# A change to a kernel

A Trainium2 kernel in raw Bass. Each change is traced through the code before it is run; then its result is given, and at the end why.

## The inputs

From the reference program:

~~~python
kernel_name = 'mk_flamingo_gated_d2_seqx_r8_ba0e2f'
~~~

The reference program's inputs, by name, type and shape:

~~~text
x: float32 [8, 56, 128]
ctx_1024: float32 [8, 1500, 128]
g_xattn: float32 [2]
g_ffn: float32 [2]
L0_ffn_w_q: float32 [128, 1024]
L0_ffn_keys: float32 [8, 32, 2, 64]
L0_ffn_w_down: float32 [8192, 128]
L0_ffn_w_up: float32 [8192, 128]
L1_xattn_Wq: float32 [128, 128]
L1_xattn_bq: float32 [128]
L1_xattn_Wk: float32 [128, 128]
L1_xattn_bk: float32 [128]
L1_xattn_Wv: float32 [128, 128]
L1_xattn_bv: float32 [128]
L1_xattn_Wo: float32 [128, 128]
L1_xattn_bo: float32 [128]
L1_ffn_W_router: float32 [128, 8]
L1_ffn_b_router: float32 [8]
L1_ffn_W1: float32 [8, 128, 512]
L1_ffn_b1: float32 [8, 512]
L1_ffn_W2: float32 [8, 512, 128]
L1_ffn_b2: float32 [8, 128]
~~~

## The kernel

This version passes the check below. Parts that the changes do not touch are left out, as marked.

~~~python
from contextlib import ExitStack
import concourse.bass as bass
from concourse import mybir
ALU = mybir.AluOpType
ACT = mybir.ActivationFunctionType
AX_X = mybir.AxisListType.X
F32 = mybir.dt.float32
BF16 = mybir.dt.bfloat16
F16 = mybir.dt.float16
I32 = mybir.dt.int32
U32 = mybir.dt.uint32
P = 128
BIG = 1.0e20
# ... lines 14 to 23 stand in the diff
    NS = NI // C
    assert NS * C == NI and NS < LB and D == P
    BS = LB * (NJ + NS - 2)
    assert NI <= 2048
    STEPS = NJ + NS - 1
    PADJ = NS - 1
    JW = NJ + PADJ
    SLOT = C + 1
    OFF = float(NS * SLOT + 1)
    NEVER = 4096.0
    assert 2 * LB * SLOT - OFF <= 2048
# ... lines 35 to 49 stand in the diff
    DH = D // NH
    HQ = NH * NJ
    NCH = -(-NI // P)
    VT, VTW = NH // 2, 2 * DH + 1
    VW = VT * VTW
    UNITS = NH // 2 * NPIECE
    PRODUCTS = ((0, 0), (1, 0), (2, 0), (0, 2), (0, 1), (1, 1))
    NPR = len(PRODUCTS) * 2 * DH
    KPIECE = 375
# ... lines 59 to 66 stand in the diff
    NE, F = W1.shape[0], W1.shape[2]
    FC = F // P
    TT = TOK // 4
    CUT = 3 * TT
    LN_COLS = ((0, TOK),) + 3 * ((0, CUT), (CUT, TOK))
    LN_BANK = (0, 0, 7, 0, 3, 0, 3)
    TILES = (range(3), range(3, 4))
    assert CUT % NJ == 0
    with ExitStack() as ctx:
        def sb(name, shape, dt=F32):
            return ctx.enter_context(nc.sbuf_tensor(name, shape, dt))
        def sem(name):
            return ctx.enter_context(nc.semaphore(name))
        banks = ctx.enter_context(nc.psum_tensor("banks", [P, 8, 512], F32))
        ps = [banks[:, i, :] for i in range(8)]
        ctxT = sb("ctxT", [P, NB * NI])
        N_DIST, N_NAT, N_JUMP, N_R = NB * BS + P, RING * NS * D, NJ * C, (STEPS + 1) * SLOT
        arena = sb("arena", [P, N_DIST + N_NAT + N_JUMP + N_R])
        o_nat, o_jump, o_R = N_DIST, N_DIST + N_NAT, N_DIST + N_NAT + N_JUMP
        dist = arena[0:C, 0:N_DIST]
        nat = arena[0:C, o_nat:o_jump].rearrange("c (r s d) -> c r s d", r=RING, s=NS)
        jump = arena[:, o_jump:o_R]
# ... lines 89 to 104 left out
        assert o_nv + N_B // 2 <= 10 * N_B
        gate = work[:, 10 * N_B:]
        taken = 0
        def later(rows, n, dt=F32):
            nonlocal taken
            words = n if dt == F32 else -(-n // 2)
            ap = work[0:rows, taken:taken + words]
            taken += words
# ... lines 113 to 123 stand in the diff
        G = 2 * DH
        meanw = sb("meanw", [P, P])
        ones = sb("ones", [P, P])
        blk = sb("blk", [P, P])
# ... lines 128 to 131 left out
        twice = sb("twice", [P, SLOT * 2])
        one16 = sb("one16", [P, P], F16)
        never16 = sb("never16", [P, P], F16)
        minusb = sb("minusb", [P, P], BF16)
        rowc2 = sb("rowc2", [C, NS])
        rowc21 = sb("rowc21", [C, NS])
        acc = sb("acc", [P, STEPS], F16)
        blk16 = sb("blk16", [P, P], F16)
# ... lines 140 to 142 left out
        hit_at = mring[:, NB * ZW:NB * ZW + 2 * SLOT]
        EB = work[0:C, 6 * N_B:6 * N_B + NB * ZW].rearrange("c (b j) -> c b j", b=NB)
        assert NB * ZW + 2 * SLOT <= 2 * N_B and NB * ZW <= 2 * N_B
        Pm = R[0:C, 0:2 * NS * 2 * NJ].rearrange("c (r s n) -> c r s n", r=2, s=NS)
        U = work[:, 8 * N_B:8 * N_B + NB // 2 * D].rearrange("p (t d) -> p t d", d=D)
        o_am = 8 * N_B + NB // 2 * D
# ... lines 149 to 152 left out
        x_tok = sb("x_tok", [TT, 4, D])
        xT = sb("xT", [P, TOK])
        xc = sb("xc", [P, TOK])
# ... lines 156 to 162 stand in the diff
        o_fold = N_R - 3 * FOLD
        wq_sb = R[:, o_fold:o_fold + FOLD]
        keyn = R[0:2 * NK, o_fold + FOLD:o_fold + 2 * FOLD].rearrange("k (c f) -> k c f", f=P)
# ... lines 166 to 168 left out
        kiota = later(TT, 2 * NHK * NK)
        mxs = sb("mxs", [TT, 4, 2 * NHK])
        ixs = sb("ixs", [TT, 4, 2 * NHK])
        score = sb("score", [TT, 4, NHK])
        idxf = sb("idxf", [TT, 4, NHK])
        idx = sb("idx", [TT, 4 * NHK], U32)
        hcol = sb("hcol", [TT, 4, NHK])
        gath = arena[0:TT, 0:4 * NHK * 2 * D].rearrange("p (t h d) -> p t h d", t=4, h=NHK)
# ... lines 177 to 216 left out
        W2s = arena[:, NE * F:2 * NE * F].rearrange("p (u d) -> p u d", d=D)
        assert 2 * NE * F <= N_DIST
        Wr = sb("Wr", [P, NE])
        brB = sb("brB", [TT, NE])
        b1s = sb("b1s", [P, NE * F // P])
        b2s = sb("b2s", [P, NE])
        eiota = sb("eiota", [TT, 4, NE])
        lg = later(TT, 6 * 4 * NE).rearrange("p (i n) -> p i n", i=6)
        rs = sb("rs", [TT, 8, 4])
        wparts = sb("wparts", [TT, 4, 3 * NE], BF16)
        wT = later(3 * NE, TOK, BF16)
        sele = prod[0:3 * NE, :].bitcast(BF16)[:, 0:NE * P].rearrange("p (e n) -> p e n", n=P)
        hT = arena[:, o_nat:o_nat + 4 * TOK].rearrange("p (r n) -> p r n", r=4)
# ... lines 230 to 244 stand in the diff
        s_std = sem("deviation_ready")
        s_xn = sem("normalized_ready")
# ... lines 247 to 258 stand in the diff
        s_dt = sem("distances_by_lane")
        s_dtc = sem("distances_by_lane_copied")
# ... lines 261 to 283 left out
        s_kd = [sem(f"key_parts_stored{r}") for r in range(KRING)]
# ... lines 285 to 343 left out
        s_hc = sem("hidden_copied")
        s_yu = sem("hidden_used")
# ... lines 346 to 371 stand in the diff
                sp.dma_start(key_parts[n // KPB, :, :, i:i + KPIECE].rearrange("x p i -> p x i"),
# ... lines 373 to 384 stand in the diff
            for a in range(2):
                for p in range(2):
                    sp.dma_start(keyn[NK * a:NK * (a + 1), 4 * p:4 * p + 4, 64 * a:64 * a + 64], kv[a, p]
                                 ).then_inc(s_keys, 16)
            sp.wait_ge(s_wz, 1)
            for dst, src in ((Wq_sb, Wq), (Wv_sb, Wv)):
                sp.dma_start(dst, src[:, :]).then_inc(s_w, 16)
            r = G
            for g in range(VT):
                q, half = 32 * (g % 4), g // 4
                sp.dma_start(WoAB[q:q + r, half, :], Wo[G * g:G * g + r, :]).then_inc(s_w, 16)
                sp.dma_start(bvAB[q:q + r, half:half + 1], bv[G * g:G * g + r].rearrange("(d a) -> d a", a=1)
                             ).then_inc(s_w, 16)
            sp.dma_start(Wr[:, :], W_router[:, :]).then_inc(s_w, 16)
            sp.dma_start(brB[:, :], bass.AP(tensor=b_router.tensor, offset=0, ap=[[0, TT], [1, NE]])
                         ).then_inc(s_w, 16)
            sp.dma_start(b2s[:, :], b2.rearrange("e d -> d e"), allow_slow_non_contiguous=True).then_inc(s_w, 16)
# ... lines 402 to 408 left out
            for r in range(KRING):
                sp.wait_ge(s_kd[r], 16 * len(range(r, NKP, KRING)))
            sp.wait_ge(s_vc, NCH // 4 * NB)
            for t in range(4):
                sp.wait_ge(s_gath[t], 16 * NHK)
            for b in range(2):
                load_key_parts(b)
            sp.wait_ge(s_otok, 4)
            load_key_parts(2)
            for b in range(3, NB):
                sp.wait_ge(s_s2, NCH * (b - 2))
                load_key_parts(b)
            sp.wait_ge(s_s2, NCH * (NB - NB % 3))
            sp.dma_start(W1s, W1.rearrange("e d f -> d e f")).then_inc(s_w12, 16)
            sp.dma_start(W2s, W2.rearrange("e (c p) d -> p (e c) d", p=P)).then_inc(s_w12, 16)
            sp.wait_ge(s_fc, 1)
            sp.dma_start(out.rearrange("b j d -> (b j) d").rearrange("(t p) d -> p t d", t=4),
                         x_tok[:, :, :]).then_inc(s_out, 16)
            sp.wait_ge(s_out, 16)
        @block.gpsimd
        def _(pool):
            n = 0
            def done(ins):
                nonlocal n
                n += 1
                ins.then_inc(s_pool, 1)
# ... lines 435 to 438 left out
            done(nc.gpsimd.iota(twice[:, :], [[1, 2 * SLOT]], base=-int(OFF), channel_multiplier=0,
                                allow_small_or_imprecise_dtypes=True))
            done(nc.gpsimd.iota(rowc2[:, :], [[2 * SLOT, NS]], base=2 - int(OFF), channel_multiplier=2,
                                allow_small_or_imprecise_dtypes=True))
            pool.wait_ge(s_pool, n)
            done(nc.gpsimd.affine_select(out=ident[:, :], in_=ident[:, :], compare_op=ALU.not_equal, fill=1.0,
# ... lines 445 to 447 left out
            bv_ = blk[:, :].rearrange("p (b s) -> p b s", s=LB)
            done(nc.gpsimd.affine_select(out=bv_, in_=bv_, compare_op=ALU.is_ge, fill=0.0,
                                         base=0, pattern=[[-LB, NB], [0, LB]], channel_multiplier=1))
            pool.wait_ge(s_pool, n)
# ... lines 452 to 466 stand in the diff
            done2 = lambda ins: ins.then_inc(s_t, 1)
            pool.wait_ge(s_lane32, 1)
# ... lines 469 to 472 left out
            done2(nc.gpsimd.tensor_scalar(mku[:, :], mk2[:, :], -1.0, 1.0, ALU.mult, ALU.add))
            done2(nc.gpsimd.memset(bvAB[:, :], 0.0))
            pool.wait_ge(s_uT, 2)
            for r in range(KRING):
                pool.wait_ge(s_kd[r], 16 * len(range(r, NKP, KRING)))
# ... lines 478 to 505 left out
            nc.gpsimd.memset(ctxT[NPR:P, 0:2 * KPW], 1.0 + 0x3F80 / 2.0 ** 23).then_inc(s_one, 1)
# ... lines 507 to 525 left out
            for b in range(NB - 1):
# ... lines 527 to 532 left out
                step(nc.gpsimd.tensor_tensor(nd[:, :, :].rearrange("p i (a q) -> p (i a) q", a=2),
                                             m4[:, :, 0, :], m4[:, :, 1, :], ALU.add))
                nc.gpsimd.tensor_tensor(half(1), half(1), mku[:, 0:1].broadcast_to([P, 2 * NJ]), ALU.add
                                        ).then_inc(s_ndm, 1)
                pool.wait_ge(s_rcp, b + 1)
                step(nc.gpsimd.tensor_tensor(half(0), half(0), half(1), ALU.mult))
                nc.gpsimd.tensor_tensor(OAB[:, :, b * NJ:(b + 1) * NJ], half(0).rearrange("p (a q) -> p a q", a=2),
                                        bvAB[:, :].unsqueeze(2).broadcast_to([P, 2, NJ]), ALU.add
                                        ).then_inc(s_ob, 1)
        @block.scalar
        def _(act):
            act.dma_start(g4[:, 0:2], bass.AP(tensor=g_xattn.tensor, offset=0, ap=[[0, P], [1, 2]])
                          ).then_inc(s_small, 16)
            act.dma_start(g4[:, 2:4], bass.AP(tensor=g_ffn.tensor, offset=0, ap=[[0, P], [1, 2]])
# ... lines 547 to 585 stand in the diff
                    act.wait_ge(s_scan, DT_STEPS * (q - 1))
                nc.scalar.activation(dts[:, (q % 2) * PIECE:(q % 2 + 1) * PIECE], ps[q % 2][:, 0:PIECE],
                                     ACT.Copy).then_inc(s_dtc, 1)
            def key_step(n):
                if n < NKP:
                    act.wait_ge(s_kp, n + 1)
                    if n >= KRING:
                        act.wait_ge(s_kd[n % KRING], 16 * (n // KRING))
                    nc.scalar.activation(kq[n % KRING][:, 0, :], ps[KBANKS[n % KRING]][:, 0:KPIECE], ACT.Identity,
                                         bias=cols[:, 1:2]).then_inc(s_kx[0], 1)
                for x in (1, 2):
                    m = n - x
                    if 0 <= m < NKP:
                        act.wait_ge(s_kr[x - 1], m + 1)
                        nc.scalar.activation(kq[m % KRING][:, x, :], ps[KBANKS[m % KRING]][:, 0:KPIECE], ACT.Identity,
                                             bias=cols[:, 1:2]).then_inc(s_kx[x], 1)
            def rise_signs(k):
                act.wait_ge(s_rise, k + 1)
# ... lines 604 to 622 stand in the diff
            for n in range(NKP, NKP + 2):
                key_step(n)
            def path_starts(g):
                for s in range(NS):
                    i = g * NS + s
# ... lines 628 to 632 left out
            def path_sums(g):
                act.wait_ge(s_ex, g + 1)
                for par in range(2):
                    nc.scalar.activation(U[64 * par:64 * par + NJ, g, :], ps[SUM_BANK[g]][64 * par:64 * par + NJ, 0:D],
                                         ACT.Copy).then_inc(s_u, 1)
# ... lines 638 to 642 left out
            nc.scalar.activation(keyT[:, :], ps[7], ACT.Copy).then_inc(s_foldc, 1)
# ... lines 644 to 648 left out
            nc.scalar.activation(fold[:, :], ps[1], ACT.Copy).then_inc(s_fold_sb, 1)
            path_sums(2)
            path_sums(3)
            def deviation(k):
                lo, hi = LN_COLS[k]
# ... lines 654 to 656 left out
            for part, tiles in enumerate(TILES):
# ... lines 658 to 660 left out
                nc.scalar.activation(x_tok[:, t0:t1, :], ps[4 + part][0:TT, t0 * D:t1 * D].rearrange(
                    "p (t d) -> p t d", d=D), ACT.Copy).then_inc(s_xnc, 1)
# ... lines 663 to 686 left out
            def maxima_rows(b):
                act.wait_ge(s_nmt, b + 1)
                nc.scalar.activation(QP[NPR:NPR + 3, :, b, :], maxrows[b % 2], ACT.Copy).then_inc(s_nmc, 1)
# ... lines 690 to 742 left out
            nc.scalar.activation(wT, ps[2].bitcast(BF16)[0:3 * NE, 0:TOK], ACT.Copy).then_inc(s_wtc, 1)
            for e in range(NE):
# ... lines 745 to 749 left out
                nc.scalar.activation(wBs[:, e % 2, :], ps[3 + e % 2][:, 0:TOK], ACT.Copy).then_inc(s_wbc, 1)
# ... lines 751 to 754 left out
            nc.scalar.activation(x_tok[:, :, :], ps[1][0:TT, :].rearrange("p (t d) -> p t d", d=D), ACT.Copy
                                 ).then_inc(s_fc, 1)
        @block.vector
        def _(ve):
            n = 0
            def link(ins):
                nonlocal n
                n += 1
                ins.then_inc(s_dve, 1)
# ... lines 764 to 770 stand in the diff
            nc.vector.memset(dist[:, NB * BS:NB * BS + P], BIG)
            link(nc.vector.memset(gate[:, :], 0.0))
            nc.vector.memset(pad0[:, :], 0.0).then_inc(s_const, 1)
            ve.wait_ge(s_pool, 6)
            link(nc.vector.tensor_scalar(lane_i[:, :], pidx[:, :], LB - 1, None, ALU.bitwise_and))
            nc.vector.tensor_scalar(rowc21[:, :], rowc2[:, :], 1.0, None, ALU.add)
# ... lines 777 to 784 left out
            nc.vector.memset(view(gate[:, :], [[SLOT, TB], [1, 1]]), -2.0 * NEVER)
            link(nc.vector.memset(R[:, 0:SLOT], BIG))
# ... lines 787 to 801 stand in the diff
                link(nc.vector.tensor_tensor(xc[:, lo:hi], xT[:, lo:hi], ps[LN_BANK[k]][:, lo:hi], ALU.subtract))
                nc.vector.tensor_tensor(xsq[:, lo:hi], xc[:, lo:hi], xc[:, lo:hi], ALU.mult).then_inc(s_cen, 1)
            def scale(k):
                lo, hi = LN_COLS[k]
# ... lines 806 to 850 stand in the diff
                    ve.wait_ge(s_uT, part + 1)
                    x4 = xT[:, :].rearrange("p (t a j) -> p t a j", a=2, j=NJ)[:, t0:t1, :, :]
                    nc.vector.scalar_tensor_tensor(
                        out=x4, in0=ps[(3, 6)[part]][:, :].rearrange("p (t a j) -> p t a j", a=2, j=64)[
                            :, t0:t1, :, 0:NJ], scalar=gt[:, 0:1], in1=x4, op0=ALU.mult, op1=ALU.add
                        ).then_inc(s_xr, 1)
                    ve.wait_ge(s_xr, part + 1)
                def choose(t):
                    ve.wait_ge(s_sim, t + 1)
                    sims = ps[t][0:TT, :].rearrange("p (g k) -> p g k", k=NK)
                    eq = prod[0:TT, 0:2 * NHK * NK]
                    eq3 = eq.rearrange("p (g k) -> p g k", k=NK)
                    link(nc.vector.tensor_reduce(mxs[:, t, :], sims, AX_X, ALU.max))
# ... lines 864 to 869 left out
                    nc.vector.tensor_scalar(idx[:, t * NHK:(t + 1) * NHK], idxf[:, t, :], float(NK * NK + NK), None,
                                            ALU.add).then_inc(s_idx, 1)
# ... lines 872 to 890 left out
                def down(t):
# ... lines 892 to 894 left out
                    nc.vector.tensor_reduce(hcol[:, t, :], pr, AX_X, ALU.add).then_inc(s_hcol, 1)
# ... lines 896 to 904 left out
                def add_memory(part):
                    lo, hi = LN_COLS[3 + part]
                    ve.wait_ge(s_oT, part + 1)
                    nc.vector.scalar_tensor_tensor(out=xT[:, lo:hi], in0=ps[(1, 6)[part]][:, lo:hi], scalar=gt[:, 2:3],
                                                   in1=xT[:, lo:hi], op0=ALU.mult, op1=ALU.add).then_inc(s_xr, 1)
# ... lines 910 to 921 left out
            def attention_layer():
# ... lines 923 to 1003 left out
                def add_attention(part):
                    lo, hi = LN_COLS[5 + part]
                    ve.wait_ge(s_wo, part + 1)
                    link(nc.vector.tensor_scalar(xc[:, lo:hi], ps[1][:, lo:hi], cols[:, 2:3], None, ALU.add))
                    nc.vector.scalar_tensor_tensor(out=xT[:, lo:hi], in0=xc[:, lo:hi], scalar=gt[:, 1:2],
                                                   in1=xT[:, lo:hi], op0=ALU.mult, op1=ALU.add).then_inc(s_xr, 1)
# ... lines 1010 to 1022 left out
            def expert_layer():
# ... lines 1024 to 1045 left out
                for part in range(3):
                    piece = wparts[:, :, part * NE:(part + 1) * NE]
# ... lines 1048 to 1064 left out
                nc.vector.scalar_tensor_tensor(out=xT[:, :], in0=xsq[:, :], scalar=gt[:, 3:4], in1=xT[:, :],
                                               op0=ALU.mult, op1=ALU.add).then_inc(s_xr, 1)
            shift = [LB - 1] + list(range(LB - 1)) + [2 * LB - 1] + list(range(LB, 2 * LB - 1))
            three = lambda a: a.rearrange("p (t c) -> p t c", c=C)
            def jump_inputs(k):
                t = k * TB
                nc.vector.tensor_tensor(three(left[k % 2]), R_slot(t, TB, 1, C), R_slot(t, TB, 0, C), ALU.is_lt)
                nc.vector.tensor_tensor(three(rise[k % 2]), R_slot(t + 1, TB, 0, C),
# ... lines 1073 to 1075 left out
                ve.wait_ge(s_sgn, k + 1)
                nc.vector.tensor_tensor(never[k % 2], rises, left[k % 2], ALU.is_lt).then_inc(s_nv, 1)
            def jump_targets(k):
# ... lines 1079 to 1085 stand in the diff
                nc.vector.tensor_tensor(m, R_slot(t, 1, 1, C), R_slot(t, 1, 0, C), ALU.min)
                link(nc.vector.stream_shuffle(R_slot(t + 1, 1, 0, 1), R_slot(t, 1, C, 1), shift))
                if t % DT_STEPS == 0:
                    ve.wait_ge(s_dtc, t // DT_STEPS + 1)
                d = dts[:, (t % (2 * DT_STEPS)) * C:(t % (2 * DT_STEPS) + 1) * C]
                nc.vector.tensor_tensor_scan(view(R, [[1, C]], (t + 1) * SLOT + 1), m, d,
                                             R[:, (t + 1) * SLOT:(t + 1) * SLOT + 1], ALU.min, ALU.add
                                             ).then_inc(s_scan, 1)
                if t % TB == 1 and t >= TB:
                    jump_inputs(t // TB - 1)
                if t % TB == 3 and t >= TB:
                    rows_not_left(t // TB - 1)
                if t % TB == 4 and t >= 2 * TB:
# ... lines 1099 to 1105 left out
            ve.wait_ge(s_carry, NTB)
            for t in range(STEPS - 1, 0, -1):
# ... lines 1108 to 1110 left out
                nc.vector.scalar_tensor_tensor(
# ... lines 1112 to 1114 left out
                    op0=ALU.is_equal, op1=ALU.mult, accum_out=acc[:, t - 1:t]).then_inc(s_hit, 1)
# ... lines 1116 to 1119 left out
            nc.vector.tensor_scalar(zt[:, :, STEPS:ZW], first[:, :].unsqueeze(2), 2.0 * (NS * SLOT - 1) - OFF, None,
                                    ALU.mult).then_inc(s_z, 1)
            ve.wait_ge(s_kd[KRING - 1], 16 * len(range(KRING - 1, NKP, KRING)))
            nc.vector.memset(U, 0.0)
            ve.wait_ge(s_eb, 1)
            for half in range(2):
                b0, b1 = half * NB // 2, (half + 1) * NB // 2
# ... lines 1127 to 1129 left out
            for i in range(NB // 2 * NS):
                g, s = i // NS, i % NS
# ... lines 1132 to 1139 left out
            ve.wait_ge(s_gate, 1)
            memory_layer()
            attention_layer()
# ... lines 1143 to 1154 stand in the diff
                                 ).then_inc(s_mean, 1)
            def variance_of(k):
                lo, hi = LN_COLS[k]
# ... lines 1158 to 1204 stand in the diff
                for i in range(DT_STEPS):
                    t = q * DT_STEPS + i
                    src = view(dist[:, :], [[JW - 1, P]], t + PADJ)
                    last = nc.tensor.transpose(ps[q % 2][:, i * C:(i + 1) * C], src, ident[0:C, 0:C])
                last.then_inc(s_dt, 1)
            def keys_of(n):
                if n >= KRING:
                    pe.wait_ge(s_kx[2], n - KRING + 1)
                nc.tensor.matmul(ps[KBANKS[n % KRING]][:, 0:KPIECE], Wk_sb[:, :],
                                 ctxT[:, n * KPIECE:(n + 1) * KPIECE], start=True, stop=False,
                                 skip_group_check=True).then_inc(s_kp, 1)
            def take_off(n, x):
                pe.wait_ge(s_kx[x], n + 1)
                nc.tensor.matmul(ps[KBANKS[n % KRING]][:, 0:KPIECE], minusb[:, :], kq[n % KRING][:, x, :],
                                 start=False, stop=(x == 1), skip_group_check=True).then_inc(s_kr[x], 1)
            def key_step(n):
                if n + 1 < NKP:
                    keys_of(n + 1)
                if n < NKP:
                    take_off(n, 0)
                if n >= 1:
                    take_off(n - 1, 1)
            def jump_codes(k):
                pe.wait_ge(s_nv, k + 1)
                if k >= 1:
                    pe.wait_ge(s_carry, k)
                inner = view(ps[3], [[SLOT, TB], [1, C]], 1)
                nc.tensor.matmul(ps[3][:, 0:TB * SLOT], one16[:, :], steps16[:, :], start=True, stop=False,
                                 skip_group_check=True)
# ... lines 1234 to 1254 stand in the diff
            key_step(NKP)
            for t in range(STEPS - 1, 0, -1):
                pe.wait_ge(s_hit, STEPS - t)
                nc.tensor.matmul(ps[2][:, t - 1:t], blk16[:, :], acc[:, t - 1:t], start=True, stop=True
                                 ).then_inc(s_hop, 1)
            pe.wait_ge(s_z, 1)
            for half in range(2):
                last = nc.tensor.matmul(ps[half][0:C, 0:NB // 2 * ZW], ones[:, 0:C],
# ... lines 1263 to 1266 left out
            pe.wait_ge(s_kx[2], NKP)
# ... lines 1268 to 1275 left out
            def sums(g, par):
                b = 2 * g + par
                if par == 0:
                    pe.wait_ge(s_pm, NS * (g + 1))
                pe.wait_ge(s_nat2[b], 16)
# ... lines 1281 to 1349 left out
            for part in range(2):
                lo, hi = LN_COLS[3 + part]
                pe.wait_ge(s_xn, 3 + part)
                nc.tensor.matmul(ps[2][:, lo:hi], Wq_sb, xnT[:, lo:hi], start=True, stop=True).then_inc(s_q, 1)
# ... lines 1354 to 1367 left out
            def project_output(part):
                lo, hi = LN_COLS[5 + part]
                pe.wait_ge(s_ob, hi // NJ)
# ... lines 1371 to 1395 left out
            def weigh_values(g):
# ... lines 1397 to 1401 left out
                for t in range(VT):
                    q, o = 32 * (t % 4), (t // 4) * 2 * NJ
                    v0 = (g * VT + t) * VTW
                    last = nc.tensor.matmul(ps[6 + b % 2][q:q + 32, o:o + 2 * NJ], vals[0:rows, v0:v0 + 32],
                                            Pt[0:rows, g % 2, 2 * t * NJ:2 * (t + 1) * NJ],
                                            start=(c == 0 and t < 4), stop=(c == NCH - 1),
                                            skip_group_check=True)
# ... lines 1409 to 1418 left out
            for b in range(NB):
                pe.wait_ge(s_nmc, b + 1)
                for c in range(NCH):
# ... lines 1422 to 1426 left out
                    for m in range(NH // 2):
                        if m % 4 == 0 and len(units) > 1:
                            row_scores(*units.pop(0))
                        bank = ps[2 + 2 * (g % 2) + m // (NH // 4)]
# ... lines 1431 to 1483 left out
            for i in range(NE * FC):
# ... lines 1485 to 1490 left out
                if i % FC == FC - 1:
# ... lines 1492 to 1497 left out
                    nc.tensor.matmul(ps[3 + e % 2][:, 0:TOK], sele[:, e, :], wT, start=True, stop=True
# ... lines 1499 to 1502 left out
            pe.wait_ge(s_xr, 7)
            for t in range(4):
# ... lines 1505 to 1511 stand in the diff
def kernel(**inputs):
    import numpy as np
    from concourse import bacc
# ... lines 1515 to 1520 stand in the diff
        a = np.ascontiguousarray(laid[name])
        arrays[f"in_{name}"] = a
        args.append(nc.dram_tensor(f"in_{name}", a.shape, mybir.dt.from_np(a.dtype), kind="ExternalInput").ap())
    shape = np.asarray(inputs["x"]).shape
    args.append(nc.dram_tensor("out_x", shape, mybir.dt.float32, kind="ExternalOutput").ap())
    build_gated_layers(nc, *args)
    r = run_bass_kernel_spmd(nc, [arrays], core_ids=[0])
    return r.results[0]["out_x"]
~~~

## The check

Each version is built for the chip and then run in the instruction-level simulator with its race detector on. The run must end, and the outputs must be finite and agree with the reference within bounds. A version can fail by a data race, a semaphore race, a deadlock, NaN or inf, wrong values, a read of memory that it has not written, or a refusal by the build. The simulator fills memory that was never written with NaN and refuses most reads of bytes that still belong to an earlier tile. The race detector takes semaphore waits and drains, with what follows from them, as order. Queue order serves between TensorE's matmuls and transposes, except in the row-tile case below; on another engine it does not order a compute instruction's write after an earlier compute instruction's read, whatever the distance. It also counts as data races, when nothing orders them, two engines on one PSUM bank and 32-partition quadrant, reads included; two matmuls from different row tiles of one tiling mode into one bank and quadrant; and two Pool instructions in which different Q7 cores both read or both write the same 16 partitions, the cores being counted from each operand's start partition. A wait on an engine's compute instruction covers its earlier compute instructions. Most reads of SBUF or PSUM bytes last written under another tensor's name are refused, padding included.

## Change 1, to the kernel above

~~~diff
--- before.py
+++ after.py
@@ -14,10 +14,10 @@
 EPS = 1.0e-5
 def view(ap, dims, offset=0):
     return bass.AP(tensor=ap.tensor, offset=ap.offset + offset, ap=[list(ap.ap[0])] + dims)
-def build_gated_layers(nc, x, ctx_in, g_xattn, g_ffn, w_q, keys, w_tab, Wq, bq, Wk, bk, Wv, bv, Wo, bo,
+def build_gated_layers(nc, x_T, ctx_T, ctx_nat, g_xattn, g_ffn, w_q, keys, w_tab, Wq, bq, Wk, bk, Wv, bv, Wo, bo,
                        W_router, b_router, W1, b1, W2, b2, out):
-    NB, NJ, D = x.shape
-    NI = ctx_in.shape[1]
+    NB, NJ, D = out.shape
+    NI = ctx_T.shape[1] // NB
     TOK = NB * NJ
     LB = P // NB
     C = 100
@@ -35,15 +35,17 @@
     PIECE = 500
     NPIECE = NI // PIECE
     SPP = PIECE // C
+    PAIRS = NB // 2
+    UN = NPIECE * PAIRS
+    J64 = P // 2
+    SQ_RING, D_RING = 3, 3
     TB = 5
     NTB = STEPS // TB
     assert NTB * TB == STEPS
     RING = 4
     KRING = 4
     HOPS_A_LOAD = 10
-    AHEAD = 3
     DT_STEPS = PIECE // C
-    JQ = NS * D + 3 * NS * NJ
     NHK, NK = keys.shape[0], keys.shape[1]
     FOLD = w_q.shape[1]
     NH = 16
@@ -59,8 +61,9 @@
     KPB = NI // KPIECE
     NKP = NB * KPB
     KBANKS = (4, 5, 6, 7)
-    FIRST = 4
-    assert KPIECE * KPB == NI and KRING == len(KBANKS) and NKP == 2 * FIRST + 2 * (NTB - 2)
+    KEYS_OF_CHUNK = [0, 1] + 7 * [3] + 5 * [2]
+    KEY_STEPS = [range(sum(KEYS_OF_CHUNK[:k]), sum(KEYS_OF_CHUNK[:k + 1])) for k in range(NTB)]
+    assert KPIECE * KPB == NI and KRING == len(KBANKS) and NKP == sum(KEYS_OF_CHUNK)
     MAXROW_AT = 10
     BESIDE = 3
     assert UNITS // BESIDE <= MAXROW_AT
@@ -113,11 +116,14 @@
             assert taken <= 10 * N_B + TB * SLOT
             return ap if dt == F32 else ap.bitcast(dt)
         steps16 = sb("steps16", [P, TB * SLOT], F16)
-        sq = jump[0:C, 0:NS * D]
-        absum = jump[0:C, NS * D:NS * D + 2 * NS * NJ].rearrange("c (a n) -> c a n", a=2)
-        dtmp = jump[0:C, NS * D + 2 * NS * NJ:NS * D + 3 * NS * NJ]
-        aa = sb("aa", [C, NB, NS])
-        bbB = jump[0:C, JQ:JQ + TOK]
+        o_sd = SQ_RING * 2 * PIECE
+        o_xm = o_sd + D_RING * PIECE
+        sqT = jump[:, 0:o_sd].rearrange("p (r h i) -> p r h i", r=SQ_RING, h=2)
+        sd = jump[:, o_sd:o_xm].rearrange("p (r i) -> p r i", r=D_RING)
+        xm2 = jump[:, o_xm:o_xm + NB * J64].rearrange("p (b j) -> p b j", b=NB)
+        xn2 = jump[:, o_xm + NB * J64:o_xm + 2 * NB * J64].rearrange("p (b j) -> p b j", b=NB)
+        assert o_xm + 2 * NB * J64 <= N_JUMP
+        bbc = sb("bbc", [P, PAIRS])
         ident = sb("ident", [P, P])
         Wk_sb = sb("Wk_sb", [P, D])
         key_parts = nc.dram_tensor("key_parts", (NB, 3, P, NI), BF16, kind="Internal").ap()
@@ -156,7 +162,6 @@
         xsq = sb("xsq", [P, TOK])
         rstd = sb("rstd", [P, TOK])
         xnT = sb("xnT", [P, TOK])
-        xm2 = jump[:, JQ + TOK:JQ + 2 * TOK]
         epsc = sb("epsc", [P, 1])
         pad0 = sb("pad0", [P, 1])
         SUM_BANK = (6, 7, 5, 4)
@@ -230,15 +235,15 @@
         wBs = arena[:, o_nat + 4 * TOK:o_nat + 6 * TOK].rearrange("p (r n) -> p r n", r=2)
         s_x = sem("x_loaded")
         s_small = sem("small_loaded")
-        s_nat = [sem(f"nat_loaded{r}") for r in range(NB)]
-        s_nat2 = [sem(f"nat_again{b}") for b in range(NB)]
+        s_ctx = [sem(f"context_piece_loaded{u}") for u in range(UN)]
+        s_mw = sem("mean_weights_ready")
+        s_xmz = sem("query_pads_zeroed")
+        s_nat2 = [sem(f"nat_loaded{b}") for b in range(NB)]
         s_pool = sem("pool_done")
         s_const = sem("constants_done")
         s_blk = sem("lanes_of_a_batch_in_float16")
         s_dve = sem("dve_done")
         s_act = sem("act_done")
-        s_xT = sem("xT_transposed")
-        s_xTe = sem("xT_copied")
         s_mean = sem("mean_ready")
         s_cen = sem("centred_squares_ready")
         s_var = sem("variance_ready")
@@ -247,12 +252,8 @@
         s_xm = sem("queries_scaled")
         s_bb = sem("query_norms_ready")
         s_bbe = sem("query_norms_copied")
-        s_ct = sem("context_transposed")
-        s_ctA = sem("context_copied_by_act")
-        s_ctV = sem("context_copied_by_dve")
         s_sq = sem("context_squared")
-        s_aa = sem("context_norms_ready")
-        s_ab = sem("norm_sums_ready")
+        s_turn = sem("distances_turned")
         s_dot = sem("dots_ready")
         s_d2 = sem("squared_distances_ready")
         s_dist = sem("distances_ready")
@@ -346,26 +347,19 @@
         s_yc = sem("expert_output_added")
         s_fT = sem("output_transposed")
         s_fc = sem("output_copied")
+        def piece(a, u):
+            n, g = u // PAIRS, u % PAIRS
+            return a.rearrange("p (b i) -> p b i", b=NB)[:, 2 * g:2 * g + 2, n * PIECE:(n + 1) * PIECE]
         R_slot = lambda k, n, lo, cnt: view(R[:, :], [[SLOT, n], [1, cnt]], k * SLOT + lo)
         block = ctx.enter_context(nc.Block())
         @block.sync
         def _(sp):
-            sp.dma_start(x_tok[:, :, :], x.rearrange("b j d -> (b j) d").rearrange("(t p) d -> p t d", t=4)
-                         ).then_inc(s_x, 16)
-            for b in range(NB):
-                if b >= RING:
-                    sp.wait_ge(s_ct, NPIECE * (b - RING + 1))
-                    sp.wait_ge(s_sq, b - RING + 1)
-                sp.dma_start(nat[:, b % RING, :, :], ctx_in[b].rearrange("(s c) d -> c s d", c=C)
-                             ).then_inc(s_nat[b], 16)
+            sp.dma_start(xT[:, :], x_T[:, :]).then_inc(s_x, 16)
+            for u in range(UN):
+                sp.dma_start(piece(ctxT, u), piece(ctx_T, u)).then_inc(s_ctx[u], 16)
             sp.dma_start(Wk_sb[:, :], Wk[:, :]).then_inc(s_wk, 16)
             for i, src in enumerate((bq, bk, bo)):
                 sp.dma_start(cols[:, i:i + 1], src.rearrange("(d a) -> d a", a=1)).then_inc(s_wk, 16)
-            for b in range(RING):
-                sp.wait_ge(s_ct, NPIECE * (b + RING + 1))
-                sp.wait_ge(s_sq, b + RING + 1)
-                sp.dma_start(nat[:, b, :, :], ctx_in[b].rearrange("(s c) d -> c s d", c=C)
-                             ).then_inc(s_nat2[b], 16)
             def store_keys(n):
                 sp.wait_ge(s_kx[2], n + 1)
                 i = n % KPB * KPIECE
@@ -373,12 +367,15 @@
                              kq[n % KRING]).then_inc(s_kd[n % KRING], 16)
             for n in range(NKP):
                 store_keys(n)
+                if n % 5 == 2 and n // 5 < RING:
+                    b = n // 5
+                    sp.dma_start(nat[:, b, :, :], ctx_nat[:, b, :, :]).then_inc(s_nat2[b], 16)
             sp.wait_ge(s_dt, NTB * TB // DT_STEPS)
             for b in range(RING, NB):
                 sp.wait_ge(s_hop, HOPS_A_LOAD * (b - RING) + 1)
                 o = (b - RING) * NS * D
                 sp.dma_start(dist[:, o:o + NS * D].rearrange("c (s d) -> c s d", d=D),
-                             ctx_in[b].rearrange("(s c) d -> c s d", c=C)).then_inc(s_nat2[b], 16)
+                             ctx_nat[:, b, :, :]).then_inc(s_nat2[b], 16)
             sp.wait_ge(s_keyz, 1)
             sp.dma_start(wq_sb[:, :], w_q[:, :]).then_inc(s_keys, 16)
             kv = keys.rearrange("(m a) k p f -> a p k m f", a=2)
@@ -452,15 +449,6 @@
             nc.gpsimd.affine_select(out=bv_, in_=bv_, compare_op=ALU.is_ge, fill=0.0,
                                     base=LB - 1, pattern=[[LB, NB], [0, LB]], channel_multiplier=-1
                                     ).then_inc(s_const, 1)
-            pool.wait_ge(s_bbe, 1)
-            for b in range(NB):
-                pool.wait_ge(s_aa, b + 1)
-                if b >= 2:
-                    pool.wait_ge(s_d2, b - 1)
-                nc.gpsimd.tensor_tensor(
-                    absum[:, b % 2, :].rearrange("c (s j) -> c s j", j=NJ),
-                    aa[:, b, :].unsqueeze(2).broadcast_to([C, NS, NJ]),
-                    bbB[:, b * NJ:(b + 1) * NJ].unsqueeze(1).broadcast_to([C, NS, NJ]), ALU.add).then_inc(s_ab, 1)
             pool.wait_ge(s_rise, NTB)
             nc.gpsimd.memset(keyn, 0.0).then_inc(s_keyz, 1)
             s_t = s_tabs
@@ -547,39 +535,23 @@
                           ).then_inc(s_small, 16)
             act.wait_ge(s_small, 32)
             nc.scalar.activation(gt[:, :], g4[:, :], ACT.Tanh).then_inc(s_gate, 1)
-            act.wait_ge(s_xT, 1)
-            nc.scalar.activation(xT[:, :], ps[0][:, 0:TOK], ACT.Copy).then_inc(s_xTe, 1)
-            def first_pieces(b):
-                for n in range(NPIECE - 1):
-                    act.wait_ge(s_ct, NPIECE * b + n + 1)
-                    nc.scalar.activation(ctxT[:, b * NI + n * PIECE:b * NI + (n + 1) * PIECE],
-                                         ps[1 + n][:, 0:PIECE], ACT.Copy).then_inc(s_ctA, 1)
-            def squares(b):
-                act.wait_ge(s_nat[b], 16)
-                if b >= 1:
-                    act.wait_ge(s_aa, b)
-                nc.scalar.activation(sq[:, :], nat[:, b % RING, :, :].rearrange("c s d -> c (s d)"), ACT.Square
-                                     ).then_inc(s_sq, 1)
-            def dist_of(b):
-                act.wait_ge(s_d2, b + 1)
-                nc.scalar.activation(view(dist[:, :], [[JW, NS], [1, NJ]], b * BS + PADJ),
-                                     dtmp[:, :].rearrange("c (s j) -> c s j", j=NJ), ACT.Sqrt
+            def squares(u):
+                act.wait_ge(s_ctx[u], 16)
+                if u >= SQ_RING:
+                    act.wait_ge(s_dot, u - SQ_RING + 1)
+                nc.scalar.activation(sqT[:, u % SQ_RING, :, :], piece(ctxT, u), ACT.Square).then_inc(s_sq, 1)
+            def dist_of(u):
+                n, g = u // PAIRS, u % PAIRS
+                act.wait_ge(s_turn, u + 1)
+                nc.scalar.activation(view(dist[:, :], [[JW, SPP], [BS, 2], [1, NJ]], 2 * g * BS + n * SPP * JW + PADJ),
+                                     view(ps[2 + 4 * (u % 2)][0:C, :], [[P, SPP], [J64, 2], [1, NJ]]), ACT.Sqrt
                                      ).then_inc(s_dist, 1)
-            first_pieces(0)
             squares(0)
-            first_pieces(1)
             act.wait_ge(s_var, 1)
-            act.wait_ge(s_const, 3)
+            act.wait_ge(s_mw, 1)
             nc.scalar.activation(rstd[:, :], ps[0][:, 0:TOK], ACT.Sqrt, bias=epsc[:, 0:1]).then_inc(s_std, 1)
             squares(1)
-            for b in range(2, AHEAD):
-                first_pieces(b)
-                squares(b)
-            for b in range(NB):
-                dist_of(b)
-                if b + AHEAD < NB:
-                    first_pieces(b + AHEAD)
-                    squares(b + AHEAD)
+            squares(2)
             def lane_distances(q):
                 act.wait_ge(s_dt, q + 1)
                 if q >= 2:
@@ -604,19 +576,21 @@
                 if k >= 1:
                     act.wait_ge(s_nv, k)
                 nc.scalar.activation(rises, rise[k % 2][:, :], ACT.Sign).then_inc(s_sgn, 1)
-            lane_distances(0)
-            lane_distances(1)
+            for u in range(UN):
+                dist_of(u)
+                if u + SQ_RING < UN:
+                    squares(u + SQ_RING)
+                if u % PAIRS == 0 and u > 0:
+                    lane_distances(u // PAIRS - 1)
+            lane_distances(2)
             act.wait_ge(s_wk, 16 * 4)
-            for i in range(2 * FIRST):
-                key_step(i)
-                if i == FIRST - 1:
-                    lane_distances(2)
+            key_step(0)
             rise_signs(0)
             lane_distances(3)
             for k in range(2, NTB):
                 rise_signs(k - 1)
-                key_step(2 * FIRST + 2 * (k - 2))
-                key_step(2 * FIRST + 2 * (k - 2) + 1)
+                for i in KEY_STEPS[k]:
+                    key_step(i)
                 if k + 2 < NTB:
                     lane_distances(k + 2)
             rise_signs(NTB - 1)
@@ -764,7 +738,9 @@
                 ve.wait_ge(s_dve, n)
             nc.vector.memset(meanw[:, :], 1.0 / D)
             nc.vector.memset(ones[:, :], 1.0)
-            nc.vector.memset(epsc[:, :], EPS)
+            nc.vector.memset(epsc[:, :], EPS).then_inc(s_mw, 1)
+            nc.vector.memset(xm2, 0.0)
+            nc.vector.memset(xn2, 0.0).then_inc(s_xmz, 1)
             nc.vector.memset(e_last[:, :], 2.0 * (NS * SLOT - 1) - OFF)
             nc.vector.memset(view(dist[:, :], [[BS, NB], [JW, NS], [1, PADJ]]), BIG)
             nc.vector.memset(view(dist[:, :], [[BS, NB], [1, BS - NS * JW]], NS * JW), BIG)
@@ -787,15 +763,6 @@
             link(nc.vector.tensor_scalar(R[:, 0:1], lane[:, :], 0.0, BIG, ALU.is_gt, ALU.mult))
             link(nc.vector.scalar_tensor_tensor(out=twice[:, :], in0=lane[:, 0:1].broadcast_to([P, 2 * SLOT]),
                                                 scalar=2.0 * SLOT, in1=twice[:, :], op0=ALU.mult, op1=ALU.add))
-            nc.vector.tensor_scalar(steps16[:, :].rearrange("p (t c) -> p t c", c=SLOT),
-                                    view(twice[:, :], [[0, TB], [2, SLOT]]), -1.0, None, ALU.add
-                                    ).then_inc(s_const, 1)
-            ve.wait_ge(s_const, 3)
-            ve.wait_ge(s_pool, 9)
-            nc.vector.tensor_copy(one16[:, :], ident[:, :])
-            nc.vector.tensor_scalar(minusb[:, :], ident[:, :], -1.0, None, ALU.mult)
-            nc.vector.tensor_scalar(never16[:, :], ident[:, :], -NEVER, None, ALU.mult)
-            nc.vector.tensor_copy(blk16[:, :], blk[:, :]).then_inc(s_blk, 1)
             def centre(k):
                 lo, hi = LN_COLS[k]
                 ve.wait_ge(s_mean, k + 1)
@@ -806,45 +773,38 @@
                 ve.wait_ge(s_std, k + 1)
                 link(nc.vector.reciprocal(rstd[:, lo:hi], rstd[:, lo:hi]))
                 nc.vector.tensor_tensor(xnT[:, lo:hi], xc[:, lo:hi], rstd[:, lo:hi], ALU.mult).then_inc(s_xn, 1)
-            def row_squares(b):
-                ve.wait_ge(s_sq, b + 1)
-                nc.vector.tensor_reduce(aa[:, b, :], sq[:, :].rearrange("c (s d) -> c s d", d=D), AX_X, ALU.add
-                                        ).then_inc(s_aa, 1)
-            def last_piece(b):
-                ve.wait_ge(s_ct, NPIECE * (b + 1))
-                nc.vector.tensor_copy(ctxT[:, b * NI + 2 * PIECE:(b + 1) * NI], ps[3][:, 0:PIECE]
-                                      ).then_inc(s_ctV, 1)
-            last_piece(0)
             centre(0)
-            last_piece(1)
-            row_squares(0)
+            nc.vector.tensor_scalar(steps16[:, :].rearrange("p (t c) -> p t c", c=SLOT),
+                                    view(twice[:, :], [[0, TB], [2, SLOT]]), -1.0, None, ALU.add
+                                    ).then_inc(s_const, 1)
+            ve.wait_ge(s_const, 3)
+            ve.wait_ge(s_pool, 9)
+            nc.vector.tensor_copy(one16[:, :], ident[:, :])
+            nc.vector.tensor_scalar(minusb[:, :], ident[:, :], -1.0, None, ALU.mult)
+            nc.vector.tensor_scalar(never16[:, :], ident[:, :], -NEVER, None, ALU.mult)
+            nc.vector.tensor_copy(blk16[:, :], blk[:, :]).then_inc(s_blk, 1)
             ve.wait_ge(s_std, 1)
-            for k, (lo, hi) in enumerate(((0, NJ), (NJ, TOK))):
+            ve.wait_ge(s_xmz, 1)
+            xn_b = xnT[:, :].rearrange("p (b j) -> p b j", j=NJ)
+            for b0, b1 in ((0, 2), (2, NB)):
+                lo, hi = b0 * NJ, b1 * NJ
                 link(nc.vector.reciprocal(rstd[:, lo:hi], rstd[:, lo:hi]))
                 link(nc.vector.tensor_tensor(xnT[:, lo:hi], xc[:, lo:hi], rstd[:, lo:hi], ALU.mult))
-                nc.vector.tensor_scalar(xm2[:, lo:hi], xnT[:, lo:hi], -2.0, None, ALU.mult).then_inc(s_xm, 1)
-            nc.vector.tensor_tensor(xsq[:, :], xnT[:, :], xnT[:, :], ALU.mult).then_inc(s_cen, 1)
-            last_piece(2)
-            row_squares(1)
+                nc.vector.tensor_scalar(xm2[:, b0:b1, 0:NJ], xn_b[:, b0:b1, :], -2.0, None, ALU.mult
+                                        ).then_inc(s_xm, 1)
+            nc.vector.tensor_tensor(xn2[:, :, 0:NJ], xn_b, xn_b, ALU.mult).then_inc(s_cen, 1)
             ve.wait_ge(s_bb, 1)
-            nc.vector.tensor_copy(bbB[:, :], ps[0][0:C, 0:TOK]).then_inc(s_bbe, 1)
-            def d2_of(b):
-                ve.wait_ge(s_dot, b + 1)
-                ve.wait_ge(s_ab, b + 1)
-                if b >= 1:
-                    ve.wait_ge(s_dist, b)
-                for part, (lo, hi) in enumerate(((0, 8), (8, NS))):
-                    bank = ps[4 + 2 * (b % 2) + part]
-                    last = nc.vector.tensor_tensor(dtmp[:, lo * NJ:hi * NJ], bank[0:C, 0:(hi - lo) * NJ],
-                                                   absum[:, b % 2, lo * NJ:hi * NJ], ALU.add)
-                link(last)
-                nc.vector.tensor_scalar(dtmp[:, :], dtmp[:, :], 0.0, None, ALU.max).then_inc(s_d2, 1)
-            for b in range(NB):
-                d2_of(b)
-                if b + AHEAD < NB:
-                    last_piece(b + AHEAD)
-                if b + AHEAD <= NB:
-                    row_squares(b + AHEAD - 1)
+            nc.vector.tensor_copy(bbc[:, :], ps[1][:, 0:PAIRS]).then_inc(s_bbe, 1)
+            ve.wait_ge(s_bbe, 1)
+            def d2_of(u):
+                ve.wait_ge(s_dot, u + 1)
+                if u >= D_RING:
+                    ve.wait_ge(s_turn, u - D_RING + 1)
+                g = u % PAIRS
+                nc.vector.tensor_scalar(sd[:, u % D_RING, :], ps[4 + u % 2][:, 0:PIECE], bbc[:, g:g + 1], 0.0,
+                                        ALU.add, ALU.max).then_inc(s_d2, 1)
+            for u in range(PAIRS + 1):
+                d2_of(u)
             def memory_layer():
                 def add_alignment(part):
                     t0, t1 = TILES[part][0], TILES[part][-1] + 1
@@ -1079,7 +1039,12 @@
                 ve.wait_ge(s_code, k + 1)
                 nc.vector.tensor_tensor_scan(where[:, k * TB * SLOT:(k + 1) * TB * SLOT], gate[:, :],
                                              ps[3][:, 0:TB * SLOT], 0.0, ALU.add, ALU.max).then_inc(s_carry, 1)
+            D2_AT = {2: 5, 4: 6, 5: 7, 7: 9, 9: 10, 10: 11}
             for t in range(STEPS):
+                if t in D2_AT:
+                    d2_of(D2_AT[t])
+                if t == 5:
+                    d2_of(8)
                 m = mring[:, (t % (2 * TB)) * C:(t % (2 * TB) + 1) * C]
                 if t >= 1:
                     ve.wait_ge(s_scan, t)
@@ -1143,12 +1108,6 @@
             expert_layer()
         @block.tensor
         def _(pe):
-            pe.wait_ge(s_x, 16)
-            pe.wait_ge(s_pool, 9)
-            pe.wait_ge(s_const, 3)
-            for t in range(4):
-                last = nc.tensor.transpose(ps[0][:, t * TT:(t + 1) * TT], x_tok[:, t, :], ident[0:TT, 0:TT])
-            last.then_inc(s_xT, 1)
             def mean_of(k):
                 lo, hi = LN_COLS[k]
                 nc.tensor.matmul(ps[LN_BANK[k]][:, lo:hi], meanw[:, :], xT[:, lo:hi], start=True, stop=True
@@ -1158,47 +1117,42 @@
                 pe.wait_ge(s_cen, k + 1 + (k > 0))
                 nc.tensor.matmul(ps[LN_BANK[k]][:, lo:hi], meanw[:, :], xsq[:, lo:hi], start=True, stop=True
                                  ).then_inc(s_var, 1)
-            def dots(b):
-                pe.wait_ge(s_ctA, (NPIECE - 1) * (b + 1))
-                pe.wait_ge(s_ctV, b + 1)
-                if b >= 2:
-                    pe.wait_ge(s_d2, b - 1)
-                for s in range(NS):
-                    bank, o = (ps[4 + 2 * (b % 2)], s) if s < 8 else (ps[5 + 2 * (b % 2)], s - 8)
-                    last = nc.tensor.matmul(bank[0:C, o * NJ:(o + 1) * NJ],
-                                            ctxT[:, b * NI + s * C:b * NI + (s + 1) * C],
-                                            xm2[:, b * NJ:(b + 1) * NJ], start=True, stop=True)
+            def dots(u):
+                n, g = u // PAIRS, u % PAIRS
+                pe.wait_ge(s_ctx[u], 16)
+                if u < 2:
+                    pe.wait_ge(s_xm, u + 1)
+                else:
+                    pe.wait_ge(s_d2, u - 1)
+                for h in range(2):
+                    nc.tensor.matmul(ps[4 + u % 2][h * J64:(h + 1) * J64, 0:PIECE], xm2[:, 2 * g + h, :],
+                                     piece(ctxT, u)[:, h, :], start=True, stop=False, skip_group_check=True)
+                pe.wait_ge(s_sq, u + 1)
+                for h in range(2):
+                    last = nc.tensor.matmul(ps[4 + u % 2][h * J64:(h + 1) * J64, 0:PIECE], ones[:, 0:J64],
+                                            sqT[:, u % SQ_RING, h, :], start=False, stop=True,
+                                            skip_group_check=True)
                 last.then_inc(s_dot, 1)
-            def context_rows(b):
-                pe.wait_ge(s_nat[b], 16)
-                for n in range(NPIECE):
-                    if b >= 1:
-                        if n < NPIECE - 1:
-                            pe.wait_ge(s_ctA, (NPIECE - 1) * (b - 1) + n + 1)
-                        else:
-                            pe.wait_ge(s_ctV, b)
-                    for i in range(SPP):
-                        last = nc.tensor.transpose(ps[1 + n][:, i * C:(i + 1) * C],
-                                                   nat[:, b % RING, n * SPP + i, :], ident[0:C, 0:C])
-                    last.then_inc(s_ct, 1)
-            pe.wait_ge(s_xTe, 1)
+            def turn(u):
+                pe.wait_ge(s_d2, u + 1)
+                if u >= 2:
+                    pe.wait_ge(s_dist, u - 1)
+                for s in range(SPP):
+                    last = nc.tensor.transpose(view(ps[2 + 4 * (u % 2)][0:C, :], [[1, P]], s * P),
+                                               sd[:, u % D_RING, s * C:(s + 1) * C], ident[:, :])
+                last.then_inc(s_turn, 1)
+            pe.wait_ge(s_mw, 1)
+            pe.wait_ge(s_x, 16)
             mean_of(0)
-            context_rows(0)
-            context_rows(1)
             variance_of(0)
-            context_rows(2)
-            for b in range(NB):
-                if b < 2:
-                    pe.wait_ge(s_xm, b + 1)
-                dots(b)
-                if b == 0:
-                    pe.wait_ge(s_cen, 2)
-                    nc.tensor.matmul(ps[0][0:C, 0:TOK], ones[:, 0:C], xsq[:, :], start=True, stop=True
-                                     ).then_inc(s_bb, 1)
-                if b + AHEAD < NB:
-                    context_rows(b + AHEAD)
-            pe.wait_ge(s_dist, NB)
-            pe.wait_ge(s_bbe, 1)
+            dots(0)
+            pe.wait_ge(s_cen, 2)
+            for g in range(PAIRS):
+                last = nc.tensor.matmul(ps[1][:, g:g + 1], xn2[:, 2 * g:2 * g + 2, :].rearrange("p b j -> p (b j)"),
+                                        ones[:, 0:1], start=True, stop=True)
+            last.then_inc(s_bb, 1)
+            pe.wait_ge(s_pool, 9)
+            pe.wait_ge(s_const, 3)
             def lane_columns(q):
                 if q >= 2:
                     pe.wait_ge(s_dtc, q - 1)
@@ -1234,21 +1188,26 @@
                 nc.tensor.matmul(inner, one16[:, :], left[k % 2], start=False, stop=False, skip_group_check=True)
                 nc.tensor.matmul(inner, never16[:, :], never[k % 2], start=False, stop=True, skip_group_check=True
                                  ).then_inc(s_code, 1)
-            lane_columns(0)
-            lane_columns(1)
+            for u in range(1, UN):
+                dots(u)
+                turn(u - 1)
+                if u % PAIRS == 0:
+                    pe.wait_ge(s_dist, u)
+                    lane_columns(u // PAIRS - 1)
+            turn(UN - 1)
             pe.wait_ge(s_wk, 16 * 4)
             pe.wait_ge(s_blk, 1)
+            pe.wait_ge(s_dist, UN)
+            lane_columns(2)
             keys_of(0)
-            for i in range(2 * FIRST):
-                key_step(i)
-                if i == FIRST - 1:
-                    lane_columns(2)
+            key_step(0)
             jump_codes(0)
             lane_columns(3)
             for k in range(2, NTB):
-                key_step(2 * FIRST + 2 * (k - 2))
-                jump_codes(k - 1)
-                key_step(2 * FIRST + 2 * (k - 2) + 1)
+                for i in KEY_STEPS[k]:
+                    key_step(i)
+                    if i == KEY_STEPS[k][0]:
+                        jump_codes(k - 1)
                 if k + 2 < NTB:
                     lane_columns(k + 2)
             jump_codes(NTB - 1)
@@ -1505,7 +1464,7 @@
                 last = nc.tensor.transpose(ps[1][0:TT, t * D:(t + 1) * D], xT[:, t * TT:(t + 1) * TT],
                                            ident[:, :])
             last.then_inc(s_fT, 1)
-_INS = ["x", "ctx_1024", "g_xattn", "g_ffn", "L0_ffn_w_q", "L0_ffn_keys", "w_tab",
+_INS = ["x_T", "ctx_T", "ctx_nat", "g_xattn", "g_ffn", "L0_ffn_w_q", "L0_ffn_keys", "w_tab",
         "L1_xattn_Wq", "L1_xattn_bq", "L1_xattn_Wk", "L1_xattn_bk", "L1_xattn_Wv", "L1_xattn_bv",
         "L1_xattn_Wo", "L1_xattn_bo", "L1_ffn_W_router", "L1_ffn_b_router", "L1_ffn_W1", "L1_ffn_b1",
         "L1_ffn_W2", "L1_ffn_b2"]
@@ -1515,6 +1474,10 @@
     from concourse.bass_utils import run_bass_kernel_spmd
     nc = bacc.Bacc("TRN2", target_bir_lowering=False, num_devices=1)
     laid = dict(inputs)
+    ctx = np.asarray(inputs["ctx_1024"])
+    laid["x_T"] = np.asarray(inputs["x"]).reshape(-1, P).T
+    laid["ctx_T"] = ctx.reshape(-1, P).T
+    laid["ctx_nat"] = ctx.reshape(ctx.shape[0], -1, 100, P).transpose(2, 0, 1, 3)
     laid["w_tab"] = np.concatenate([np.asarray(inputs["L0_ffn_w_down"]), np.asarray(inputs["L0_ffn_w_up"])], axis=1)
     arrays, args = {}, []
     for name in _INS:
~~~

### Trace

1. Hunks in order.
- Signature: `x_T`, `ctx_T`, `ctx_nat` replace `x`, `ctx_in`; NB, NJ, D come from `out`, NI from `ctx_T`.
- Constants: PAIRS, UN, J64, SQ_RING, D_RING; AHEAD and JQ go.
- Key schedule: `KEYS_OF_CHUNK`, `KEY_STEPS`.
- Buffers: `sqT`, `sd`, `xm2`, `xn2` in `jump`; new `bbc`.
- Semaphores: `s_ctx[u]`, `s_mw`, `s_xmz`, `s_turn` in; `s_nat`, `s_xT`, `s_xTe`, `s_ct`, `s_ctA`, `s_ctV`, `s_aa`, `s_ab` out.
- Sync: `xT` and the `ctxT` pieces are loaded directly; `nat` loads move into the key stores.
- Pool: the `absum` loop goes.
- ACT: `squares(u)`, `dist_of(u)`, `lane_distances` interleaved with them.
- DVE: pad memsets, `bbc`, `d2_of(u)`, part of it inside the scan loop (`D2_AT`).
- PE: `dots(u)` into banks 4/5, `turn(u)` into banks 2/3 and 6/7, `lane_columns(0)` and `(1)` inside the u loop.
- Host: transposed inputs.

2. Sizes. The old copies of `ctxT` split a batch into 3 pieces of 500, so NI = 1500 and NS = 15. The key list sums to 0+1+21+10 = 32 = NKP = NB*4, so NB = 8 and LB = 16. It has 14 chunks, so STEPS = 70 and NJ = 56. JW = 70, PADJ = 14, BS = 16*69 = 1104, PAIRS = 4, UN = 12, SPP = 5. N_JUMP = 5600; the new overlays end at 3000+1500+1024 = 5524, inside the assert. Semaphores: 12+3 come in, 8+7 leave, net zero.

3. Start of the chain. PE waits `s_mw` (meanw, ones and epsc, since the increment covers earlier DVE work) and `s_x` before `mean_of(0)`. ACT's sqrt waits `s_var` and `s_mw`, so losing `s_const` 3 there matters only for `epsc`, which `s_mw` covers. `s_const` still gets three increments and PE waits for `s_pool` 9 and `s_const` 3 before any `turn` uses `ident`.

4. Dots. u=0 waits `s_ctx[0]` and `s_xm` 1, which covers batches 0 and 1; u=1 waits `s_xm` 2. u=5 waits `s_d2` 4, so d2_of(3) has left bank 5. Outputs sit at partitions 0:64 and 64:128, width 500, within one bank. The start matmuls clear separate quadrants, and the second pair accumulates on set bits. The pads 56..63 of `xm2` and `xn2` are zeroed before `s_xmz`. `sqT` slot u%3 is rewritten after `s_dot >= u-2`, after its last reader.

5. Norms. `xn2` as [128,128] against `ones[:,0:1]` gives one value per (h, j) row, in ps[1][:, g]. `lane_columns(1)` later writes bank 1, with the old `s_bbe` wait gone; PE has by then waited for `s_d2`, and every d2_of follows the `bbc` copy on DVE, so the bank is free.

6. Turn. Five transposes at s*128 reach column 640: does the last cross a bank? s=4 starts exactly at 512, the next bank's first column, so each output stays in one bank: 2 then 3, or 6 then 7. Reuse at u waits `s_dist >= u-1`, the reader of u-2. ACT's read of s*128 + h*64 + j matches. `sd` slot reuse waits `s_turn >= u-2`. Bank 3 goes to `jump_codes` only after `s_dist` 12, as do banks 4 to 7 to the keys.

7. DVE inside the scan. d2_of(0..4) come first. The scan at t=0 needs `s_dtc` 1, hence `s_dist` 4; PE reaches `lane_columns(0)` after dots(4), turn(3): dots(4) needs `s_d2` 3, turn(3) needs 4. No cycle. At t=5 `s_dtc` 2 needs turn(7), hence `s_d2` 8; d2 of 5, 6, 7 and 8 are issued at t=2, 4, 5 and 5 ahead of that wait. t=10 needs `s_dist` 12, with d2_of(11) issued at t=10 ahead of the wait. No deadlock. What else shares `jump` during these steps is in left-out lines.

8. Distance layout. dist_of(u) writes 2g*BS + h*BS + (5n+s)*70 + 14 + j. So after u = 0..3 only rows 0..4 of every batch are written; rows 10..14 come with u = 8..11.

9. What does `lane_columns(0)` read? It is issued at u=4 after `pe.wait_ge(s_dist, u)`, that is 4. `src = view(dist[:, :], [[JW - 1, P]], t + PADJ)` reads lane*69 + t + 14 for all 128 lanes, t = 0..4. Lane s < 15 of a batch falls at s*70 + 14 + (t-s). For s = 0..4 this is a pad or a row of piece 0, written. For s = 5..14 the in-row offset is 14+t-s, at least 0 and at most 13: the BIG pad. So real lanes read only written words.

10. The sixteenth lane remains. Lane 15 at t=0 reads 15*69 + 14 = 1049. Row 14 spans 980..1049, its data 994..1049, so word 1049 is row 14's j = 55. Does a memset fill it? The first memset writes `[[BS, NB], [JW, NS], [1, PADJ]]`, ending in row 14 at 993. The second starts at NS*JW = 1050. The third starts at NB*BS = 8832. None covers 1049, nor b*1104 + 1049 for the other batches. At t = 1..4 the lane reads 1050..1053, BIG.

11. Who writes word 1049? First dist_of(8..11), the n=2 pieces. dist_of(8) waits `s_turn` 9, and turn(8) stands after `lane_columns(0)` in the PE queue. The write is therefore always later: an ordered read of an unwritten word, certain on every schedule and no race. Before the change, `pe.wait_ge(s_dist, NB)` stood in front of `lane_columns(0)`, so the word held a finite distance; that wait left with the old loop.

12. Does the value matter? The transpose puts it in ps[0] row 15, `dts` carries it, and the scan adds it in lane 15; `shift` begins with LB - 1, so lane 0 takes lane 15's result. NaN would enter the path cost. The read itself comes earlier.

13. `lane_columns(1)`, t = 5..9 after `s_dist` 8: lanes s ≤ 9 read rows of pieces 0 and 1, higher lanes read pads, lane 15 reads 1054..1058. Sound. `lane_columns(2)` waits `s_dist` 12.

14. Remaining places. `nat` loads after key stores n = 2, 7, 12, 17 write bytes nobody loads earlier now. KEY_STEPS runs 0; 1..3; and so on to 31, agreeing on PE and ACT. The host transposes match `(b j)` and `c b s d`.

15. Ranking. The waits and banks of the new pipeline hold; the early `lane_columns(0)` reads, in the unused sixteenth lane of each batch at t=0, a word written only by a later piece. The expected first failure is that unwritten read, ahead of the NaN it would spread.

Verdict before the run: it reads memory that it has not written, or goes out of bounds (chance of passing: 7 in 100).

### Result

The version produced NaN or inf.

~~~text
NonfiniteError: banks has 800 nan elements, 1.25%
~~~

## Trying a fix

Steps 10 to 12: the 800 NaN elements of `banks` are lane 15 of 8 batches times C = 100 columns, 1.25% of the 128 by 500 read of `lane_distances(0)`. A second fault waits behind: `rows_not_left(0)` at t=8 needs `dist_of(11)`, yet `d2_of(11)` stands at t=10.

~~~diff
--- before.py
+++ after.py
@@ -744,5 +744,5 @@
             nc.vector.memset(e_last[:, :], 2.0 * (NS * SLOT - 1) - OFF)
             nc.vector.memset(view(dist[:, :], [[BS, NB], [JW, NS], [1, PADJ]]), BIG)
-            nc.vector.memset(view(dist[:, :], [[BS, NB], [1, BS - NS * JW]], NS * JW), BIG)
+            nc.vector.memset(view(dist[:, :], [[BS, NB], [1, BS - NS * JW + 1]], NS * JW - 1), BIG)
             nc.vector.memset(dist[:, NB * BS:NB * BS + P], BIG)
             link(nc.vector.memset(gate[:, :], 0.0))
@@ -1040,5 +1040,5 @@
                 nc.vector.tensor_tensor_scan(where[:, k * TB * SLOT:(k + 1) * TB * SLOT], gate[:, :],
                                              ps[3][:, 0:TB * SLOT], 0.0, ALU.add, ALU.max).then_inc(s_carry, 1)
-            D2_AT = {2: 5, 4: 6, 5: 7, 7: 9, 9: 10, 10: 11}
+            D2_AT = {2: 5, 4: 6, 5: 7, 6: 9, 7: 10, 8: 11}
             for t in range(STEPS):
                 if t in D2_AT:
~~~

Word 1049 of each batch holds BIG for the early read; `dist_of(8..11)` overwrite it later, ordered through `s_d2` and `s_turn`. `d2_of(10)` and `d2_of(11)` now precede the `s_sgn` wait at t=8, which ACT can meet only after `dist_of(11)`; their own waits need no scan after t=5. Lane 15 merely carries larger finite costs. The remaining risk is a left-out buffer sharing `jump` with `sqT`, `sd` or `xm2` during the first scan steps. Chance of passing: 77 in 100.

The patched version passed the check.

The run confirms that both hunks together pass, but not either one alone; the patched version was not run on a chip. The patch cures the fault: the extra BIG word fills what `lane_columns(0)` reads early, and that early read stays. No run showed the deadlock; its cure rests on the queues, and the line that opens `rows_not_left` is among the left-out ones, while the `s_sgn` wait in that function is printed. The patch gives up the later places of `d2_of(9)` to `d2_of(11)` in the scan loop. No printed line shows another place to mend.

## Why change 1 failed

The deciding rule is the stated check's: memory that was never written holds NaN, and ordering a read does not supply the missing value. Before the change, `pe.wait_ge(s_dist, NB)` put every distance in place before the first `lane_columns`.

The second fault has its own rule. A wait can never be met when the increment it needs depends on work that stands behind the wait in the same engine's queue. DVE waited for ACT's sign, ACT first needed all the distances, and the last of these needed later DVE work. The patch puts that work in front of the wait.

A chip would read leftover bytes. Ordinary values vanish beside BIG in that lane, but NaN or a hugely negative value could reach lane 0 through `shift`. Those contents are not known, so the harm of this read is unclear. The deadlock does not depend on them.

The trace in hindsight. Steps 9 to 11 decided it: the address arithmetic and the removed wait are right. Step 12 is right that the read comes before the scan, but step 15 is false on how it surfaces: "ahead of the NaN it would spread". The transpose's read raised no refusal; the report is NaN in `banks`.

Step 7 counts one too few at "needs turn(7), hence `s_d2` 8": `lane_distances(1)` follows `dist_of(8)`, so `s_dtc` 2 needs `s_turn` 9 and `s_d2` 9. `d2_of(8)` at t = 5 precedes the wait, so that wait is met. Likewise at "hence `s_dist` 4": `lane_distances(0)` follows `dist_of(4)`, so the wait needs 5, covered by `d2_of(4)`.

"No deadlock" in step 7 is false, and so is step 15's claim that the waits hold: step 7 followed the `s_dtc` waits but not the `s_sgn` wait at t = 8. The patched version issues `d2_of(9)`, `d2_of(10)` and `d2_of(11)` at t = 6, 7 and 8, ahead of it. Step 7 left sharing of `jump` to omitted lines; the patched version passes with that layout.

To carry over. When a wait for all producers is split into waits for parts, compute every address that each early strided read touches, idle lanes included, and find who has written each word by then. When producers move into a consumer's loop, follow every wait in that loop back through the other queues, not only the wait for the data.
